# Masked cross-attention, output projection, layer norms and Hadamard-rotated gated feed-forward

A Trainium2 kernel in raw Bass, and a series of changes to it. Each change is traced through the code, then its result is given.

Four stages run in turn: `prepare` makes keys, values and queries, `attention` forms exponentials and weighted sums, `project` applies the output projection and the norms, and `ffn` applies a gated feed-forward. Most operands of the large products are split into a high F32R part, written by a scalar Copy, and a low part, written by a vector subtract, and `split_product` adds three of the four cross products in PSUM. In each stage a `Block` gives every engine its own queue, and counting semaphores order the queues: each producer raises one on completion and each consumer waits for a count computed from batch, pass and chunk. Many buffers are reused by index modulo 2 or 4, and a second set of waits keeps a writer behind the last reader of its slot.

## The inputs

The reference program's inputs, by name, type and shape:

~~~text
x: float32 [4, 512, 512]
ctx_2048: float32 [4, 1601, 512]
mask_BxS2_ik0: int32 [4, 1601]
L0_xattn_Wq: float32 [512, 512]
L0_xattn_bq: float32 [512]
L0_xattn_Wk: float32 [512, 512]
L0_xattn_bk: float32 [512]
L0_xattn_Wv: float32 [512, 512]
L0_xattn_bv: float32 [512]
L0_xattn_Wo: float32 [512, 512]
L0_xattn_bo: float32 [512]
L0_xattn_ln_gamma: float32 [512]
L0_xattn_ln_beta: float32 [512]
L0_xattn_residual_scale: float32 []
L0_ffn_SU_ug: float32 [512]
L0_ffn_SU_dp: float32 [2048]
L0_ffn_Wscale_ug: float32 [4096]
L0_ffn_Wscale_dp: float32 [512]
L0_ffn_W_up: float32 [2048, 512]
L0_ffn_W_gate: float32 [2048, 512]
L0_ffn_W_down: float32 [512, 2048]
~~~

## The kernel

This version passes the check below. Parts that the changes do not touch are left out, as marked.

~~~python
import numpy as np
import concourse.bass as bass
from concourse import mybir
from contextlib import ExitStack
F32 = mybir.dt.float32
F32R = mybir.dt.float32r
I32 = mybir.dt.int32
ALU = mybir.AluOpType
ACT = mybir.ActivationFunctionType
B, S, H, T = 4, 512, 512, 1601
NH = 16
HD = H // NH
INTER = 2048
P = 128
HC = H // P
ST = S // P
TT = -(-T // P)
TLAST = T - (TT - 1) * P
TE = T + T % 2
TP = TT * P
LOW = float(np.float32(np.exp(-50.0)))
HIGH = float(np.float32(np.exp(50.0)))
EPS = 1e-5
PAIRS = B * NH // 2
class Mem:
    def __init__(self, nc, stack, prefix):
        self.nc, self.stack, self.prefix = nc, stack, prefix
    def sb(self, name, shape, dt=F32):
        return self.stack.enter_context(self.nc.sbuf_tensor(f"{self.prefix}_{name}", shape, dt))
    def ps(self, name, shape, dt=F32):
        return self.stack.enter_context(self.nc.psum_tensor(f"{self.prefix}_{name}", shape, dt))
    def sem(self, name):
        return self.stack.enter_context(self.nc.semaphore(f"{self.prefix}_{name}"))
    def sems(self, name, n):
        return [self.sem(f"{name}{i}") for i in range(n)]
NORM_STEPS = ST + 11
def row_moments(nc, dve, src, src_wait, step, base, ve_done, root_done, call, m):
# ... lines 38 to 44 left out
    v.tensor_tensor(m.mean[:], mean[:, 0], mean[:, 1], ALU.add).then_inc(step, 1)
    v.tensor_tensor(m.diff[:], mean[:, 0], mean[:, 1], ALU.subtract).then_inc(step, 1)
    v.tensor_tensor(m.ve[:], m2[:, 0], m2[:, 1], ALU.add).then_inc(step, 1)
    dve.wait_ge(step, base + ST + 3)
    v.tensor_scalar(m.mean[:], m.mean[:], 0.5, None, ALU.mult).then_inc(step, 1)
    v.scalar_tensor_tensor(m.diff[:], m.diff[:], 0.25, m.diff[:], ALU.mult, ALU.mult).then_inc(step, 1)
    v.tensor_scalar(m.ve[:], m.ve[:], 1.0 / H, EPS, ALU.mult, ALU.add).then_inc(step, 1)
    dve.wait_ge(step, base + ST + 6)
    v.tensor_tensor(m.ve[:], m.ve[:], m.diff[:], ALU.add).then_inc(ve_done, 1)
    dve.wait_ge(root_done, call + 1)
    v.reciprocal(m.inv[:], m.root[:]).then_inc(step, 1)
    dve.wait_ge(step, base + ST + 7)
    v.tensor_tensor(m.tmp[:], m.inv[:], m.inv[:], ALU.mult).then_inc(step, 1)
    dve.wait_ge(step, base + ST + 8)
    v.tensor_tensor(m.tmp[:], m.tmp[:], m.ve[:], ALU.mult).then_inc(step, 1)
    dve.wait_ge(step, base + ST + 9)
    v.tensor_scalar(m.tmp[:], m.tmp[:], -0.5, 1.5, ALU.mult, ALU.add).then_inc(step, 1)
    dve.wait_ge(step, base + ST + 10)
    v.tensor_tensor(m.inv[:], m.inv[:], m.tmp[:], ALU.mult).then_inc(step, 1)
    dve.wait_ge(step, base + ST + 11)
class Moments:
# ... lines 66 to 69 left out
def bcast(vec, n):
    return vec.rearrange("(o n) -> o n", o=1).to_broadcast([P, n])
def at_least(eng, sem, value):
    if not (isinstance(value, int) and value <= 0):
        eng.wait_ge(sem, value)
def split_product(nc, out, stationary, moving, chunks=HC, first=True, final=True):
    parts = [(c, a, z) for c in range(chunks) for a, z in ((0, 0), (0, 1), (1, 0))]
    for n, (c, a, z) in enumerate(parts):
        last = nc.tensor.matmul(out, stationary(a, c), moving(z, c),
                                start=first and n == 0, stop=final and n == len(parts) - 1)
    return last
def prepare(nc, io, scr):
    TILES = [3, 3, 3, TT - 9]
    FROM = [0, 3, 6, 9]
    WIDTH = [3 * P, 3 * P, 3 * P, TE - 9 * P]
    WMAX = max(WIDTH)
    NP = len(TILES)
    NORM, TRANS, QUERY = 1, 2, 3
    VD = 2 * HD + 2
    with ExitStack() as stack:
        m = Mem(nc, stack, "pp")
        ident = m.sb("ident", [P, P])
        wraw = [m.sb(f"wraw{i}", [P, HC, H]) for i in range(2)]
        wk, wv, wq = (m.sb(n, [P, 2, HC, H], F32R) for n in ("wk", "wv", "wq"))
        bk, bq = m.sb("bk", [P, HC]), m.sb("bq", [P, HC])
        raw = [m.sb(f"raw{i}", [P, HC, WMAX]) for i in range(2)]
        cs = [m.sb(f"cs{i}", [P, 2, HC, WMAX], F32R) for i in range(2)]
        kf = m.sb("kf", [P, HC, WMAX])
        ks = m.sb("ks", [P, 2, HC, WMAX], F32R)
        vf = [m.sb(f"vf{i}", [P, NH, HD]) for i in range(2)]
        vs = m.sb("vs", [P, NH, 4, VD], F32R)
        maski, maskf = m.sb("maski", [P, TE], I32), m.sb("maskf", [P, TE])
        mcoli, mcol = m.sb("mcoli", [P, TT], I32), m.sb("mcol", [P, TT])
        wcol = m.sb("wcol", [P, TT, 2], F32R)
        ones = m.sb("ones", [P, NH, 4, 2])
        xt = m.sb("xt", [P, ST, H])
        mo = Moments(m)
        xT = m.sb("xT", [P, 2, HC, S], F32R)
        qf = [m.sb(f"qf{i}", [P, S]) for i in range(2)]
        qs = [m.sb(f"qs{i}", [P, 2, S], F32R) for i in range(2)]
        kp = [m.ps(f"kp{i}", [P, WMAX]) for i in range(2)]
        vp = [m.ps(f"vp{i}", [P, NH, HD]) for i in range(2)]
        tp = [m.ps(f"tp{i}", [P, HC, P]) for i in range(2)]
        qp = [m.ps(f"qp{i}", [P, S]) for i in range(2)]
        consts_in, pads = m.sem("consts_in"), m.sem("pads")
        w_in, w_hi, w_lo = m.sems("w_in", 3), m.sem("w_hi"), m.sem("w_lo")
        raw_in = m.sems("raw_in", 2)
        mask_in, mask_done, weight_step, weight_done, wcol_done, wcopy_done = (m.sem(n) for n in (
            "mask_in", "mask_done", "weight_step", "weight_done", "wcol_done", "wcopy_done"))
        c_hi, c_lo = m.sem("c_hi"), m.sem("c_lo")
        k_done, kf_done, k_hi, k_lo, k_stored = (m.sem(n) for n in ("k_done", "kf_done", "k_hi", "k_lo", "k_stored"))
        v_done, vf_done, v_hi, v_lo, v_stored = (m.sem(n) for n in ("v_done", "vf_done", "v_hi", "v_lo", "v_stored"))
        x_in, norm_step, ve_done, root_done, xn_done, t_done, x_hi, x_lo = (m.sem(n) for n in (
            "x_in", "norm_step", "ve_done", "root_done", "xn_done", "t_done", "x_hi", "x_lo"))
        q_done, qf_done, q_hi, q_lo = (m.sem(n) for n in ("q_done", "qf_done", "q_hi", "q_lo"))
        q_stored = m.sems("q_stored", 2)
        V_DMAS = 5
        def over_batches(eng, batch):
            with eng.Fori(0, B - 1) as b:
                batch(b, False)
            batch(B - 1, True)
        with nc.Block() as block:
            @block.sync
            def _(sp):
                def weights(i, w):
                    sp.dma_start(wraw[i % 2][:], io[w].rearrange("(c p) n -> p c n", p=P)).then_inc(w_in[i], 16)
                def context(b, p):
                    t0 = FROM[p] * P
                    w = min(T - t0, WIDTH[p])
                    sp.dma_start(raw[p % 2][:, :, 0:w],
                                 io["ctxT"][b, :, t0:t0 + w].rearrange("(c p) t -> p c t", p=P)).then_inc(raw_in[p % 2], 16)
                weights(0, "wkT")
                for t, src in ((bk, "bk"), (bq, "bq"), (ident, "ident")):
                    sp.dma_start(t[:], io[src]).then_inc(consts_in, 16)
                weights(1, "wvT")
                sp.wait_ge(pads, 4)
                with sp.Fori(0, B) as b:
                    for p in range(NP):
                        sp.wait_ge(c_lo, b * NP + max(p - 1, 0))
                        context(b, p)
                        if p == 0:
                            sp.wait_ge(mask_done, b)
                            sp.wait_ge(weight_step, b)
                            row = io["mask"][b].rearrange("(o t) -> o t", o=1)
                            sp.dma_start(maski[:, 0:T], row.to_broadcast([P, T])).then_inc(mask_in, 16)
                            sp.dma_start(mcoli[:, 0:TT - 1], io["mask"][b, 0:(TT - 1) * P].rearrange("(n p) -> p n", p=P),
                                         allow_slow_non_contiguous=True).then_inc(mask_in, 16)
                            sp.dma_start(mcoli[0:TLAST, TT - 1:TT], io["mask"][b, (TT - 1) * P:T].rearrange("(p o) -> p o", o=1),
                                         allow_slow_non_contiguous=True).then_inc(mask_in, 16)
                        if p == 1:
                            sp.wait_ge(t_done, b * ST)
                            sp.dma_start(xt[:], io["x"][b].rearrange("(n p) h -> p n h", p=P)).then_inc(x_in, 16)
            @block.gpsimd
            def _(pool):
                nc.gpsimd.memset(maski[:, T - 1:TE], 0).then_inc(pads, 1)
                nc.gpsimd.memset(mcoli[:], 0).then_inc(pads, 1)
                nc.gpsimd.memset(ones[:], 1.0).then_inc(pads, 1)
                nc.gpsimd.memset(raw[(NP - 1) % 2][:, :, WMAX - 1:WMAX], 0.0).then_inc(pads, 1)
                pool.wait_ge(w_lo, 1)
                pool.dma_start(wraw[0][:], io["wqT"].rearrange("(c p) n -> p c n", p=P)).then_inc(w_in[2], 16)
                with pool.Fori(0, B) as b:
                    for p in range(NP):
                        n, t = TILES[p], FROM[p]
                        if p == 0:
                            pool.wait_ge(wcol_done, 2 * b + 2)
                            pool.wait_ge(pads, 4)
                        pool.wait_ge(v_stored, (b * V_DMAS + p) * 16)
                        both = wcol[:, t:t + n].bitcast(F32).unsqueeze(1).to_broadcast([P, NH, n, 2])
                        nc.gpsimd.tensor_tensor(vs[:, :, 0:n, 2 * HD:VD], both, ones[:, :, 0:n], ALU.mult).then_inc(wcopy_done, 1)
                        pool.wait_ge(wcopy_done, b * NP + p + 1)
                        pool.wait_ge(v_lo, b * TT + t + n)
                        full = min(n, TT - 1 - t)
                        dst = scr["v"][b].rearrange("h p t w -> p h t w")
                        pool.dma_start(dst[:, :, t:t + full], vs[:, :, 0:full].bitcast(F32)).then_inc(v_stored, 16)
                        if full < n:
                            pool.dma_start(dst[0:TLAST, :, TT - 1], vs[0:TLAST, :, full].bitcast(F32)).then_inc(v_stored, 16)
                pool.wait_ge(v_stored, B * V_DMAS * 16)
            @block.scalar
            def _(act):
                def weights(i, w):
                    act.wait_ge(w_in[i], 16)
                    nc.scalar.activation(w[:, 0], wraw[i % 2][:], ACT.Copy).then_inc(w_hi, 1)
                def context(b, p):
                    w = WIDTH[p]
                    act.wait_ge(raw_in[p % 2], b * (NP // 2 * 16) + (p // 2 + 1) * 16)
                    nc.scalar.activation(cs[p % 2][:, 0, :, 0:w], raw[p % 2][:, :, 0:w], ACT.Copy).then_inc(c_hi, 1)
                def batch(b, final):
                    for p in range(NP):
                        w = WIDTH[p]
                        if p + 1 < NP:
                            context(b, p + 1)
                        elif not final:
                            context(b + 1, 0)
# ... lines 203 to 226 left out
                        for n in range(TILES[p]):
# ... lines 228 to 236 left out
                            act.wait_ge(vf_done, i + 1)
                            nc.scalar.activation(vs[0:rows, :, n, 0:HD], vf[t % 2][0:rows], ACT.Copy).then_inc(v_hi, 1)
                        act.wait_ge(k_hi, (b * NP + p) * HC + HC)
                        act.wait_ge(k_lo, (b * NP + p) * HC + HC)
# ... lines 241 to 253 left out
            def _(dve):
                def weights(i, w):
                    dve.wait_ge(w_hi, i + 1)
                    nc.vector.tensor_tensor(w[:, 1], wraw[i % 2][:], w[:, 0].bitcast(F32), ALU.subtract).then_inc(w_lo, 1)
                def context(b, p):
                    w = WIDTH[p]
                    dve.wait_ge(c_hi, b * NP + p + 1)
                    nc.vector.tensor_tensor(cs[p % 2][:, 1, :, 0:w], raw[p % 2][:, :, 0:w],
                                            cs[p % 2][:, 0, :, 0:w].bitcast(F32), ALU.subtract).then_inc(c_lo, 1)
                def masks(b):
                    dve.wait_ge(mask_in, b * 48 + 48)
                    nc.vector.tensor_scalar(maskf[:], maski[:], 0.5, None, ALU.is_gt).then_inc(mask_done, 1)
                    dve.wait_ge(vf_done, b * TT)
                    dve.wait_ge(wcopy_done, b * NP)
                    nc.vector.tensor_scalar(mcol[:], mcoli[:], 0.5, None, ALU.is_gt).then_inc(weight_step, 1)
                    dve.wait_ge(weight_step, b + 1)
                    nc.vector.tensor_scalar(mcol[:], mcol[:], 1.0 - LOW, LOW, ALU.mult, ALU.add).then_inc(weight_done, 1)
                    dve.wait_ge(weight_done, b + 1)
                    nc.vector.tensor_copy(wcol[:, :, 0], mcol[:]).then_inc(wcol_done, 1)
                    dve.wait_ge(wcol_done, 2 * b + 1)
                    nc.vector.tensor_tensor(wcol[:, :, 1], mcol[:], wcol[:, :, 0].bitcast(F32), ALU.subtract).then_inc(wcol_done, 1)
                    dve.wait_ge(mask_done, b + 1)
                def key_lo(b, p, k):
                    w = WIDTH[p]
                    dve.wait_ge(k_hi, (b * NP + p) * HC + k + 1)
                    nc.vector.tensor_tensor(ks[:, 1, k, 0:w], kf[:, k, 0:w], ks[:, 0, k, 0:w].bitcast(F32),
                                            ALU.subtract).then_inc(k_lo, 1)
                def batch(b, final):
                    masks(b)
                    for p in range(NP):
# ... lines 284 to 288 left out
                        if p == NORM:
                            row_moments(nc, dve, xt, lambda j: dve.wait_ge(x_in, b * 16 + 16) if j == 0 else None,
                                        norm_step, b * NORM_STEPS, ve_done, root_done, b, mo)
                            for j in range(ST):
                                nc.vector.tensor_scalar(xt[:, j], xt[:, j], mo.mean[:, j:j + 1], mo.inv[:, j:j + 1],
                                                        ALU.subtract, ALU.mult).then_inc(xn_done, 1)
                        for k in range(HC):
                            dve.wait_ge(k_done, (b * NP + p) * HC + k + 1)
                            nc.vector.scalar_tensor_tensor(kf[:, k, 0:w], kp[k % 2][:, 0:w], bk[:, k:k + 1],
                                                           maskf[:, FROM[p] * P:FROM[p] * P + w],
                                                           ALU.add, ALU.mult).then_inc(kf_done, 1)
                            if k:
                                key_lo(b, p, k - 1)
                            if p == TRANS:
                                dve.wait_ge(x_hi, b * ST + k + 1)
                                cols = slice(k * P, (k + 1) * P)
                                nc.vector.tensor_tensor(xT[:, 1, :, cols], tp[k % 2][:], xT[:, 0, :, cols].bitcast(F32),
                                                        ALU.subtract).then_inc(x_lo, 1)
                            if p == QUERY:
                                dve.wait_ge(q_done, b * HC + k + 1)
# ... lines 309 to 311 left out
                                nc.vector.tensor_tensor(qs[k % 2][:, 1], qf[k % 2][:], qs[k % 2][:, 0].bitcast(F32),
                                                        ALU.subtract).then_inc(q_lo, 1)
                        key_lo(b, p, HC - 1)
                        for n in range(TILES[p]):
# ... lines 316 to 318 left out
                            nc.vector.tensor_tensor(vs[0:rows, :, n, HD:2 * HD], vf[t % 2][0:rows],
                                                    vs[0:rows, :, n, 0:HD].bitcast(F32), ALU.subtract).then_inc(v_lo, 1)
                weights(0, wk)
                context(0, 0)
# ... lines 323 to 362 left out
def attention(nc, io, scr):
    GROUPS = [3, 2, 3, 3, 2]
    FROM = [0, 3, 5, 8, 11]
    SPLIT = [True, False, True, True, False]
    NG = len(GROUPS)
    PG = 2 * NG
    GMAX = max(GROUPS)
    NSC = 2
    AHEAD = 3
    FULL = TT - 1
    SCALE = 1.0 / float(np.sqrt(HD))
    VD = 2 * HD + 2
    SLOT = {g: i for i, g in enumerate(g for g in range(PG) if SPLIT[g % NG])}
    with ExitStack() as stack:
# ... lines 377 to 391 left out
        NS = len(SLOT)
        IC = INTER // P
        STAGES = IC.bit_length() - 1
        wd = [m.sb(f"wd{i}", [P, IC, H // 2]) for i in range(2)]
        with nc.Block() as block:
            @block.sync
            def _(sp):
                def load(n, j):
                    h = n * 2 + j
                    at_least(sp, scores_done[j], n * NG)
                    for rep in range(2):
                        for half in range(2):
                            r = (rep * 2 + half) * HD
                            sp.dma_start(kst[j][r:r + HD, 0:TE].bitcast(F32), scr["k4"][half, h]).then_inc(kq_in[j], 16)
                            r = (half * 2 + rep) * HD
                            sp.dma_start(qst[j][r:r + HD].bitcast(F32), scr["q4"][half, h]).then_inc(kq_in[j], 16)
                    at_least(sp, values_done[j], n * NG)
                    sp.dma_start(vst[j][:, 0:FULL].bitcast(F32), scr["v4"][h, :, 0:FULL]).then_inc(v_in[j], 16)
                    sp.dma_start(vst[j][0:TLAST, FULL].bitcast(F32), scr["v4"][h, 0:TLAST, FULL]).then_inc(v_in[j], 16)
                def store(n, j):
                    h = n * 2 + j
                    sp.wait_ge(acc_read[j], n + 1)
                    sp.dma_start(scr["c4"][0, h], ob[j][0:HD]).then_inc(stored[j], 16)
                    sp.dma_start(scr["c4"][1, h], ob[j][HD:2 * HD]).then_inc(stored[j], 16)
                    sp.dma_start(scr["sum4"][:, h], ob[j][2 * HD:VD]).then_inc(stored[j], 16)
                sp.wait_ge(pads, 2)
                for j in range(2):
                    load(0, j)
                with sp.Fori(1, PAIRS) as n:
                    for j in range(2):
                        load(n, j)
                        store(n - 1, j)
                for j in range(2):
                    store(PAIRS - 1, j)
                    sp.wait_ge(stored[j], 48 * PAIRS)
            @block.gpsimd
            def _(pool):
                for j in range(2):
                    nc.gpsimd.memset(kst[j][:, TE:TP].bitcast(F32), 0.0).then_inc(pads, 1)
                for half in range(2):
                    cols = slice(half * (H // 2), (half + 1) * (H // 2))
                    base = half * 2 * STAGES
                    if half:
                        pool.wait_ge(fly, base)
                        pool.wait_ge(fly_out, 16)
                    pool.dma_start(wd[0][:], io["wdT"].rearrange("(c p) n -> p c n", p=P)[:, :, cols]).then_inc(fly_in, 16)
                    pool.wait_ge(fly_in, 16 * (half + 1))
                    for s in range(STAGES):
                        src, dst = wd[s % 2], wd[(s + 1) % 2]
                        z = 1 << s
                        si = src[:].rearrange("p (a two z) n -> p a two (z n)", two=2, z=z)
                        di = dst[:].rearrange("p (a two z) n -> p a two (z n)", two=2, z=z)
                        if s:
                            pool.wait_ge(fly, base + 2 * s)
                        nc.gpsimd.tensor_tensor(di[:, :, 0], si[:, :, 0], si[:, :, 1], ALU.add).then_inc(fly, 1)
                        nc.gpsimd.tensor_tensor(di[:, :, 1], si[:, :, 0], si[:, :, 1], ALU.subtract).then_inc(fly, 1)
                    pool.wait_ge(fly, base + 2 * STAGES)
                    pool.dma_start(scr["wdb"][:, :, cols], wd[STAGES % 2][:]).then_inc(fly_out, 16)
                pool.wait_ge(fly_out, 32)
            @block.scalar
            def _(act):
                with act.Fori(0, PAIRS) as n:
                    for g in range(PG):
                        size = GROUPS[g % NG]
                        act.wait_ge(scores_done[g // NG], n * NG + g % NG + 1)
                        if SPLIT[g % NG]:
                            act.wait_ge(p_lo, n * NS)
                        else:
                            act.wait_ge(values_done[g // NG], n * NG)
                        nc.scalar.activation(probs[g][:], sc[g % NSC][:, 0:size], ACT.Exp, scale=SCALE).then_inc(exp_done, 1)
                        if g and g - 1 in SLOT:
                            k = g - 1
                            act.wait_ge(clip_done, n * PG + k + 1)
                            act.wait_ge(values_done[k // NG], n * NG)
                            nc.scalar.activation(parts[SLOT[k]][:, 0], probs[k][:], ACT.Copy).then_inc(p_hi, 1)
            @block.vector
            def _(dve):
                def collect(n, j):
                    dve.wait_ge(values_done[j], (n + 1) * NG)
                    dve.wait_ge(stored[j], n * 48)
                    nc.vector.tensor_copy(ob[j][:], acc[j][:]).then_inc(acc_read[j], 1)
                def pair(n, first):
                    for g in range(PG):
                        dve.wait_ge(exp_done, n * PG + g + 1)
                        nc.vector.tensor_scalar(probs[g][:], probs[g][:], LOW, HIGH, ALU.max, ALU.min).then_inc(clip_done, 1)
                        if g and g - 1 in SLOT:
                            k = g - 1
                            part = parts[SLOT[k]]
                            dve.wait_ge(p_hi, n * NS + SLOT[k] + 1)
                            nc.vector.tensor_tensor(part[:, 1], probs[k][:], part[:, 0].bitcast(F32), ALU.subtract).then_inc(p_lo, 1)
                        if g == AHEAD and not first:
                            collect(n - 1, 1)
                        if g == NG + AHEAD:
                            collect(n, 0)
                pair(0, True)
                with dve.Fori(1, PAIRS) as n:
                    pair(n, False)
                collect(PAIRS - 1, 1)
            @block.tensor
            def _(pe):
                def scores(n, g):
                    j, k = g // NG, g % NG
                    if k == 0:
                        pe.wait_ge(kq_in[j], (n + 1) * 128)
                    at_least(pe, exp_done, n * PG + g - NSC + 1)
                    for i in range(GROUPS[k]):
# ... lines 498 to 501 left out
                def values(n, g):
# ... lines 503 to 506 left out
                    if g in SLOT:
                        pe.wait_ge(p_lo, n * NS + SLOT[g] + 1)
                    else:
                        pe.wait_ge(clip_done, n * PG + g + 1)
# ... lines 511 to 522 left out
                def pair(n, final):
                    for g in range(PG):
                        if g + AHEAD < PG:
                            scores(n, g + AHEAD)
                        elif not final:
                            scores(n + 1, g + AHEAD - PG)
                        values(n, g)
# ... lines 530 to 534 left out
def project(nc, io, scr):
    IC = INTER // P
    with ExitStack() as stack:
# ... lines 538 to 545 left out
        SUMS = B * NH * S // P
# ... lines 547 to 567 left out
        CONSTS = 10
# ... lines 569 to 572 left out
        with nc.Block() as block:
            @block.sync
            def _(sp):
                def heads(b):
                    sp.wait_ge(c_lo, b * HC)
                    for t, half in ((ca, 0), (cb, 1)):
                        sp.dma_start(t[:], scr["c"][half, b].rearrange("(c p) s -> p c s", p=P)).then_inc(ab_in, 16)
                    for c in range(HC):
                        src = scr["rec"][b, 4 * c:4 * c + 4].unsqueeze(1).to_broadcast([4, HD, S])
                        sp.dma_start(rb[:, c], src).then_inc(r_in, 16)
                def rows(b):
                    sp.wait_ge(x1_done, b * ST)
                    sp.dma_start(xt[:], io["x"][b].rearrange("(n p) h -> p n h", p=P)).then_inc(x_in, 16)
                sp.dma_start(sums[:], scr["sum"].rearrange("z (p f) -> p z f", p=P)).then_inc(sum_in, 16)
                sp.dma_start(wraw[:], io["woT"].rearrange("(c p) n -> p c n", p=P)).then_inc(w_in, 16)
                for t, src in ((ident, io["ident"]), (had, io["had"]), (bv, io["bv"]), (su, io["su_ug"]),
                               (su_dp, io["su_dp"]), (rs, bcast(io["rs"], 1)), (bo, bcast(io["bo"], H)),
                               (gamma, bcast(io["gamma"], H)), (beta, bcast(io["beta"], H)), (wsc, bcast(io["ws_dp"], H))):
                    sp.dma_start(t[:], src).then_inc(consts_in, 16)
                sp.wait_ge(rec_step, 2)
                sp.dma_start(scr["rec"].rearrange("b h s -> (b h s)").rearrange("(p f) -> p f", p=P), recip[:]).then_inc(rec_out, 16)
                sp.wait_ge(rec_out, 16)
                with sp.Fori(0, B) as b:
                    heads(b)
                    rows(b)
                sp.dma_start(wd[:], scr["wdb"]).then_inc(wd_in, 16)
            @block.gpsimd
            def _(pool):
                def join(b):
                    pool.wait_ge(ab_in, b * 32 + 32)
                    nc.gpsimd.tensor_tensor(ca[:], ca[:], cb[:], ALU.add).then_inc(ab_done, 1)
                def rows(b):
                    pool.wait_ge(x_in, b * 16 + 16)
                    nc.gpsimd.tensor_tensor(xt[:], xt[:], beta[:].unsqueeze(1).to_broadcast([P, ST, H]), ALU.add).then_inc(beta_done, 1)
                def batch(b, final):
                    if not final:
                        join(b + 1)
                    pool.wait_ge(x1_done, b * ST + ST)
                    pool.dma_start(scr["x1"][b], x1[:]).then_inc(x1_stored, 16)
                    if not final:
                        rows(b + 1)
                    for half, sem in enumerate((xs_hi, xs_lo)):
                        pool.wait_ge(sem, b * HC + HC)
                        pool.dma_start(scr["xs"][b, half], xs[:, half].bitcast(F32)).then_inc(xs_stored, 16)
                join(0)
                pool.wait_ge(consts_in, 16 * CONSTS)
                rows(0)
                over_batches(pool, batch)
                pool.wait_ge(x1_stored, B * 16)
                pool.wait_ge(xs_stored, B * 32)
                for c in range(IC):
                    pool.wait_ge(wd_lo, c + 1)
                    pool.dma_start(scr["wd"][:, c], wds[:, c % 4].bitcast(F32)).then_inc(wd_stored[c % 4], 16)
                for i in range(4):
                    pool.wait_ge(wd_stored[i], 4 * IC)
            @block.scalar
            def _(act):
                def front(b):
                    for c in range(HC):
                        act.wait_ge(c_done, b * HC + c + 1)
                        if c == 0:
                            act.wait_ge(o_done, b * ST)
                        nc.scalar.activation(cs[:, 0, c], ca[:, c], ACT.Copy).then_inc(c_hi, 1)
                def batch(b, final):
                    for r in range(2):
                        act.wait_ge(ve_done, 2 * b + r + 1)
                        nc.scalar.activation(mo.root[:], mo.ve[:], ACT.Sqrt).then_inc(root_done, 1)
                    if not final:
                        front(b + 1)
                    for c in range(HC):
                        act.wait_ge(t_done, b * HC + c + 1)
                        nc.scalar.activation(xT[:, c], tp[c][:], ACT.Copy, scale=su[:, c:c + 1]).then_inc(xT_done, 1)
                    for c in range(HC):
                        act.wait_ge(rot_done, b * HC + c + 1)
                        if c == 0:
                            act.wait_ge(xs_stored, b * 32)
                        nc.scalar.activation(xs[:, 0, c], tp[c][:], ACT.Copy).then_inc(xs_hi, 1)
                act.wait_ge(w_in, 16)
                nc.scalar.activation(wo[:, 0], wraw[:], ACT.Copy).then_inc(w_hi, 1)
                front(0)
                act.wait_ge(rs_step, 5)
                over_batches(act, batch)
                for c in range(IC):
                    act.wait_ge(wdf_done, c + 1)
                    if c >= 4:
                        act.wait_ge(wd_stored[c % 4], 16 * (c // 4))
                    nc.scalar.activation(wds[:, c % 4, 0], wdf[:, c % 2], ACT.Copy).then_inc(wd_hi, 1)
            @block.vector
            def _(dve):
                def front(b):
                    dve.wait_ge(r_in, (b + 1) * 16 * HC)
                    dve.wait_ge(ab_done, b + 1)
                    for c in range(HC):
                        nc.vector.tensor_tensor(ca[:, c], ca[:, c], rb[:, c], ALU.mult).then_inc(c_done, 1)
                    for c in range(HC):
                        dve.wait_ge(c_hi, b * HC + c + 1)
                        nc.vector.tensor_tensor(cs[:, 1, c], ca[:, c], cs[:, 0, c].bitcast(F32), ALU.subtract).then_inc(c_lo, 1)
                def norm(b, r, src, src_ready, dst, done):
                    row_moments(nc, dve, src, lambda j: dve.wait_ge(src_ready, b * ST + j + 1), norm_step,
                                (2 * b + r) * NORM_STEPS, ve_done, root_done, 2 * b + r, mo)
                    for j in range(ST):
                        nc.vector.tensor_scalar(dst[:, j], src[:, j], mo.mean[:, j:j + 1], mo.inv[:, j:j + 1],
                                                ALU.subtract, ALU.mult).then_inc(done, 1)
                def batch(b, final):
                    for j in range(ST):
                        dve.wait_ge(o_done, b * ST + j + 1)
                        nc.vector.scalar_tensor_tensor(d[:, j], op[j][:], rs[:, 0:1], bo[:], ALU.mult, ALU.add).then_inc(d_done, 1)
                    norm(b, 0, d, d_done, d, n_done)
                    for j in range(ST):
                        dve.wait_ge(n_done, b * ST + j + 1)
                        nc.vector.tensor_tensor(d[:, j], d[:, j], gamma[:], ALU.mult).then_inc(g_done, 1)
                    dve.wait_ge(beta_done, b + 1)
                    dve.wait_ge(x1_stored, b * 16)
# ... lines 686 to 692 left out
                    for dst, src, ax in ((xR, xT, "p (two z) s -> p two z s"), (xT, xR, "p (z two) s -> p two z s")):
                        si, di = src[:].rearrange(ax, two=2), dst[:].rearrange(ax, two=2)
                        for k, alu in enumerate((ALU.add, ALU.subtract)):
                            nc.vector.tensor_tensor(di[:, k], si[:, 0], si[:, 1], alu).then_inc(fly, 1)
                        dve.wait_ge(fly, b * 4 + (2 if dst is xR else 4))
                    for c in range(HC):
                        dve.wait_ge(xs_hi, b * HC + c + 1)
                        nc.vector.tensor_tensor(xs[:, 1, c], tp[c][:], xs[:, 0, c].bitcast(F32), ALU.subtract).then_inc(xs_lo, 1)
                def split_down(c):
                    dve.wait_ge(wd_hi, c + 1)
                    nc.vector.tensor_tensor(wds[:, c % 4, 1], wdf[:, c % 2], wds[:, c % 4, 0].bitcast(F32),
                                            ALU.subtract).then_inc(wd_lo, 1)
                dve.wait_ge(sum_in, 16)
                nc.vector.tensor_tensor(sums[:, 0], sums[:, 0], sums[:, 1], ALU.add).then_inc(rec_step, 1)
                dve.wait_ge(rec_step, 1)
                nc.vector.reciprocal(recip[:], sums[:, 0]).then_inc(rec_step, 1)
                dve.wait_ge(w_hi, 1)
                nc.vector.tensor_tensor(wo[:, 1], wraw[:], wo[:, 0].bitcast(F32), ALU.subtract).then_inc(w_lo, 1)
                dve.wait_ge(consts_in, 16 * CONSTS)
                nc.vector.tensor_copy(bvb[:], bv[:].unsqueeze(2).to_broadcast([P, HC, P])).then_inc(bvb_done, 1)
                nc.vector.tensor_scalar(rs[:], rs[:], 0.0, 0.3, ALU.max, ALU.min).then_inc(rs_step, 1)
                nc.vector.tensor_scalar(su[:], su[:], 1.0 / float(np.sqrt(H)), None, ALU.mult).then_inc(rs_step, 1)
                nc.vector.tensor_scalar(wsc[:], wsc[:], 1.0 / float(np.sqrt(INTER)), None, ALU.mult).then_inc(rs_step, 1)
                dve.wait_ge(bias_done, 1)
                nc.vector.tensor_tensor(bo[:], tp[0][:], bo[:], ALU.add).then_inc(rs_step, 1)
                dve.wait_ge(rs_step, 4)
                nc.vector.tensor_scalar(bo[:], bo[:], rs[:, 0:1], None, ALU.mult).then_inc(rs_step, 1)
                dve.wait_ge(rs_step, 5)
                front(0)
                over_batches(dve, batch)
                for c in range(IC):
                    dve.wait_ge(wrot_done, c + 1)
                    if c >= 2:
                        dve.wait_ge(wd_lo, c - 1)
                    nc.vector.scalar_tensor_tensor(wdf[:, c % 2], tp[c % 4][:], su_dp[:, c:c + 1], wsc[:],
                                                   ALU.mult, ALU.mult).then_inc(wdf_done, 1)
                    if c:
                        split_down(c - 1)
                split_down(IC - 1)
            @block.tensor
            def _(pe):
                def out_proj(b, tiles):
                    for j in tiles:
                        if j == 0:
                            pe.wait_ge(c_lo, b * HC + HC)
                            pe.wait_ge(d_done, b * ST)
                        split_product(nc, op[j][:], lambda t, c: cs[:, t, c, j * P:(j + 1) * P],
                                      lambda t, c: wo[:, t, c, :]).then_inc(o_done, 1)
                def batch(b, final):
                    pe.wait_ge(xn_done, b * ST + ST)
                    pe.wait_ge(xs_lo, b * HC)
                    for c in range(HC):
                        for j in range(ST):
                            last = nc.tensor.transpose(tp[c][:, j * P:(j + 1) * P], d[:, j, c * P:(c + 1) * P], ident[:])
                        last.then_inc(t_done, 1)
                    if not final:
                        out_proj(b + 1, (0, 1))
                    pe.wait_ge(fly, b * 4 + 4)
# ... lines 751 to 769 left out
def ffn(nc, io, scr, out):
    IC = 2
    GR = INTER // (IC * P)
    UN = B * IC
    with ExitStack() as stack:
# ... lines 775 to 802 left out
        with nc.Block() as block:
            @block.sync
            def _(sp):
                def load(g, k):
                    at_least(sp, ug_lo, g * 2)
                    for i, w in enumerate(("upT", "gateT")):
                        src = io[w].rearrange("(c p) n -> p c n", p=P)
                        sp.dma_start(ugr[:, i], src[:, :, bass.ds(g * IC * P, IC * P)]).then_inc(ug_in, 16)
                    at_least(sp, down_done, (g - 1) * UN)
                    sp.dma_start(wds[k][:].bitcast(F32), scr["wd"][:, bass.ds(g * IC, IC)]).then_inc(wd_in[k], 16)
                    sp.dma_start(scale[k][:], io["ws_ug"][:, :, bass.ds(g * IC, IC)]).then_inc(wd_in[k], 16)
                load(0, 0)
                for b in range(B):
                    sp.dma_start(xs[:, :, b].bitcast(F32), scr["xs"][b].rearrange("t p c s -> p t c s")).then_inc(xs_in[b], 16)
                sp.dma_start(x1[:], scr["x1"].rearrange("b p n h -> p b n h")).then_inc(x1_in, 16)
                load(1, 1)
                with sp.Fori(1, GR // 2) as i:
                    for k in range(2):
                        load(i * 2 + k, k)
                for b in range(B):
                    sp.wait_ge(y_read, ((GR - 1) * B + b + 1) * ST)
                    sp.dma_start(out[b].rearrange("(n p) h -> p n h", p=P), x1[:, b]).then_inc(out_stored, 16)
                sp.wait_ge(out_stored, B * 16)
            @block.scalar
            def _(act):
                def split_weights(g, k):
                    act.wait_ge(ug_in, (g + 1) * 32)
                    at_least(act, gate_done, (g - 1) * UN)
                    for i in range(2):
                        nc.scalar.activation(ugs[k][:, i, 0], ugr[:, i], ACT.Copy).then_inc(ug_hi, 1)
                def group(g, k, final):
                    act.wait_ge(wd_in[k], (g - k) * 16 + 32)
                    for u in range(UN):
                        n = g * UN + u
                        if u == 2 and not final:
                            split_weights(g + 1, 1 - k)
                        act.wait_ge(gate_done, n + 1)
                        at_least(act, hf_done, n - 1)
                        nc.scalar.activation(silu[u % 2][:], gp[u % 2][:], ACT.Silu,
                                             scale=scale[k][:, 1, u % IC:u % IC + 1]).then_inc(silu_done, 1)
                        act.wait_ge(hf_done, n + 1)
                        at_least(act, down_done, n - 1)
                        nc.scalar.activation(hs[u % 2][:, 0], hf[u % 2][:], ACT.Copy).then_inc(h_hi, 1)
                split_weights(0, 0)
                in_pairs(act, group)
            @block.vector
            def _(dve):
                def split_weights(g, k):
                    dve.wait_ge(ug_hi, (g + 1) * 2)
                    for i in range(2):
                        nc.vector.tensor_tensor(ugs[k][:, i, 1], ugr[:, i], ugs[k][:, i, 0].bitcast(F32),
                                                ALU.subtract).then_inc(ug_lo, 1)
                def accumulate(g, b):
                    dve.wait_ge(down_done, (g * B + b + 1) * IC)
                    if isinstance(g, int) and g == 0:
                        if b == 0:
                            dve.wait_ge(x1_in, 16)
                    else:
                        dve.wait_ge(y_read, ((g - 1) * B + b + 1) * ST)
                    for j in range(ST):
                        nc.vector.tensor_tensor(x1[:, b, j], yp[j][:], x1[:, b, j], ALU.add).then_inc(y_read, 1)
                def group(g, k, final):
                    dve.wait_ge(wd_in[k], (g - k) * 16 + 32)
                    for u in range(UN):
                        n = g * UN + u
                        if u == 2 and not final:
                            split_weights(g + 1, 1 - k)
                        dve.wait_ge(silu_done, n + 1)
                        at_least(dve, h_hi, n - 1)
                        nc.vector.scalar_tensor_tensor(hf[u % 2][:], up[u % 2][:], scale[k][:, 0, u % IC:u % IC + 1],
                                                       silu[u % 2][:], ALU.mult, ALU.mult).then_inc(hf_done, 1)
                        dve.wait_ge(h_hi, n + 1)
                        nc.vector.tensor_tensor(hs[u % 2][:, 1], hf[u % 2][:], hs[u % 2][:, 0].bitcast(F32),
                                                ALU.subtract).then_inc(h_lo, 1)
                        if u % IC == 0:
                            if u:
                                accumulate(g, u // IC - 1)
                            elif not (isinstance(g, int) and g == 0):
                                accumulate(g - 1, B - 1)
                split_weights(0, 0)
                in_pairs(dve, group)
                accumulate(GR - 1, B - 1)
# ... lines 885 to 917 left out
def build(nc, io, out):
    def scratch(name, shape, dt=F32):
        return nc.dram_tensor(f"scr_{name}", shape, dt).ap()
# ... lines 921 to 945 left out
def kernel(**inputs):
# ... lines 947 to 967 left out
    io = {k[3:]: nc.dram_tensor(k, v.shape, mybir.dt.from_np(v.dtype), kind="ExternalInput").ap()
          for k, v in arrays.items()}
    out = nc.dram_tensor("out", (B, S, H), F32, kind="ExternalOutput").ap()
# ... lines 971 to 974 left out
~~~

## The check

Each version is built for the chip and then run in the instruction-level simulator with its race detector on. The run must end, and the outputs must be finite and agree with the reference within bounds. A version can fail by a data race (a PSUM bank conflict among them), a semaphore race, a deadlock, NaN or inf, wrong values, a read of memory that it has not written, or a refusal by the build. The simulator fills memory that was never written with NaN and refuses most reads of bytes that still belong to an earlier tile.

## Change 1, to the kernel above

~~~diff
--- before.py
+++ after.py
@@ -101,7 +101,6 @@
         maski, maskf = m.sb("maski", [P, TE], I32), m.sb("maskf", [P, TE])
         mcoli, mcol = m.sb("mcoli", [P, TT], I32), m.sb("mcol", [P, TT])
         wcol = m.sb("wcol", [P, TT, 2], F32R)
-        ones = m.sb("ones", [P, NH, 4, 2])
         xt = m.sb("xt", [P, ST, H])
         mo = Moments(m)
         xT = m.sb("xT", [P, 2, HC, S], F32R)
@@ -142,7 +141,7 @@
                 for t, src in ((bk, "bk"), (bq, "bq"), (ident, "ident")):
                     sp.dma_start(t[:], io[src]).then_inc(consts_in, 16)
                 weights(1, "wvT")
-                sp.wait_ge(pads, 4)
+                sp.wait_ge(pads, 3)
                 with sp.Fori(0, B) as b:
                     for p in range(NP):
                         sp.wait_ge(c_lo, b * NP + max(p - 1, 0))
@@ -163,7 +162,6 @@
             def _(pool):
                 nc.gpsimd.memset(maski[:, T - 1:TE], 0).then_inc(pads, 1)
                 nc.gpsimd.memset(mcoli[:], 0).then_inc(pads, 1)
-                nc.gpsimd.memset(ones[:], 1.0).then_inc(pads, 1)
                 nc.gpsimd.memset(raw[(NP - 1) % 2][:, :, WMAX - 1:WMAX], 0.0).then_inc(pads, 1)
                 pool.wait_ge(w_lo, 1)
                 pool.dma_start(wraw[0][:], io["wqT"].rearrange("(c p) n -> p c n", p=P)).then_inc(w_in[2], 16)
@@ -172,10 +170,10 @@
                         n, t = TILES[p], FROM[p]
                         if p == 0:
                             pool.wait_ge(wcol_done, 2 * b + 2)
-                            pool.wait_ge(pads, 4)
                         pool.wait_ge(v_stored, (b * V_DMAS + p) * 16)
-                        both = wcol[:, t:t + n].bitcast(F32).unsqueeze(1).to_broadcast([P, NH, n, 2])
-                        nc.gpsimd.tensor_tensor(vs[:, :, 0:n, 2 * HD:VD], both, ones[:, :, 0:n], ALU.mult).then_inc(wcopy_done, 1)
+                        nc.gpsimd.tensor_copy(vs[:, :, 0:n, 2 * HD:VD],
+                                              wcol[:, t:t + n].unsqueeze(1).to_broadcast([P, NH, n, 2]).bitcast(F32)
+                                              ).then_inc(wcopy_done, 1)
                         pool.wait_ge(wcopy_done, b * NP + p + 1)
                         pool.wait_ge(v_lo, b * TT + t + n)
                         full = min(n, TT - 1 - t)
~~~

The change drops `ones` and its memset, fills the weight columns of `vs` by a `tensor_copy` from a broadcast, bitcast `wcol`, lowers the sync wait on `pads` to 3 and removes the gpsimd one. Two things are to be checked: whether the bitcast after `to_broadcast` yields the same elements as before, and whether the remaining `pads` wait covers every memset whose bytes are later loaded or read.

`wcol` is `[P, TT, 2]` in F32R, so `wcol[:, t:t + n]` holds n by 2 elements per partition, and `unsqueeze(1)` with `to_broadcast` adds a dimension of NH = 16 with step 0. F32R and F32 are both 4 bytes wide, so `bitcast(F32)` changes no step or count on either side of the broadcast. The vector already rounded the values to F32R when it wrote `wcol`, and a copy yields what a product with 1.0 yields. `pool.wait_ge(wcol_done, 2 * b + 2)` still covers both vector writes.

Three memsets now raise `pads`: `maski`, `mcoli` and column 449 of `raw[1]`. No wait precedes them on the gpsimd queue, so `sp.wait_ge(pads, 3)` is met, and only when all three are complete. Mask and context loads are issued after it. In batch 0 the vector reads the masks once `mask_in` is 48, and the scalar reads column 449 once `raw_in[1]` is 32; those loads alone raise both. The gpsimd copy touches only `wcol` and `vs`, so it needs no `pads` wait.

Verdict: it passes the check.

Result: the version passed the check.

## Change 2, on top of change 1

~~~diff
--- before.py
+++ after.py
@@ -101,6 +101,7 @@
         maski, maskf = m.sb("maski", [P, TE], I32), m.sb("maskf", [P, TE])
         mcoli, mcol = m.sb("mcoli", [P, TT], I32), m.sb("mcol", [P, TT])
         wcol = m.sb("wcol", [P, TT, 2], F32R)
+        ones = m.sb("ones", [P, NH, 4, 2])
         xt = m.sb("xt", [P, ST, H])
         mo = Moments(m)
         xT = m.sb("xT", [P, 2, HC, S], F32R)
@@ -721,7 +722,7 @@
                 for c in range(IC):
                     dve.wait_ge(wrot_done, c + 1)
                     if c >= 2:
-                        dve.wait_ge(wd_lo, c - 1)
+                        dve.wait_ge(wd_hi, c - 1)
                     nc.vector.scalar_tensor_tensor(wdf[:, c % 2], tp[c % 4][:], su_dp[:, c:c + 1], wsc[:],
                                                    ALU.mult, ALU.mult).then_inc(wdf_done, 1)
                     if c:
~~~

The change declares an SBUF tensor `ones` in `prepare` again and makes the vector wait before `wdf[:, c % 2]` is rewritten in `project` name `wd_hi` instead of `wd_lo`. Two things are to be checked: whether the `split_down` subtract of chunk `c - 2` has finished reading `wdf` before that rewrite, and whether `ones` fits in SBUF with no instruction reading it unwritten.

At c = 2 the vector rewrites `wdf[:, 0]`, the slot of chunk 0. Just ahead on its queue stands `split_down(0)`, issued at c = 1: it waits for `wd_hi` at 1, reads `wdf[:, 0]` and raises `wd_lo`. The changed line waits for `wd_hi` at c - 1 = 1, a count that the subtract itself needed before it started. That count comes from the scalar Copy of chunk 0, which waited for `wdf_done` at 1, so it vouches for the vector's queue only up to the write of chunk 0.

Queue order does not close the gap. The Trainium skill's VectorE page says that the flush between two ops is no data-visibility fence and that a next op which is not held starts earlier. The other wait there, on `wrot_done`, is for `tp[c % 4]`, which the subtract does not touch. The rewrite is therefore unordered against the subtract's read.

`ones` is 16 x 4 x 2 elements of 4 bytes, 512 bytes per partition, and the printed kernel declares the same tensor in the same place. For `ones` the diff adds a declaration and no reader, and the copy into `vs` reads `wcol`. That part is harmless; the race on `wdf` decides.

Verdict: it fails with a data race.

Result: the version failed with a data race.

~~~text
RaceCondition: Single-core race (core 0)
WRITE(pr_wdf) without proper synchronization with prior op READ(pr_wdf) which is DVE instruction #1207, but this WRITE is only synchronized with DVE instructions through #1205.
Prior Instruction I-3087 : DVE TensorTensor wait:S[pr_wd_hi]>=1 out=[dt.float32r@pr_wds_set+512:[[4096, 128], [1, 512]]] in=[dt.float32@pr_wdf_set:[[1024, 128], [1, 512]], dt.float32@pr_wds_set:[[4096, 128], [1, 512]]] op=AluOpType.subtract  update:S[pr_wd_lo]++1
[cut]
~~~

## Change 3, to the kernel above

~~~diff
--- before.py
+++ after.py
@@ -723,7 +723,7 @@
                 for c in range(IC):
                     dve.wait_ge(wrot_done, c + 1)
                     if c >= 2:
-                        dve.wait_ge(wd_lo, c - 1)
+                        dve.wait_ge(wd_hi, c - 1)
                     nc.vector.scalar_tensor_tensor(wdf[:, c % 2], tp[c % 4][:], su_dp[:, c:c + 1], wsc[:],
                                                    ALU.mult, ALU.mult).then_inc(wdf_done, 1)
                     if c:
~~~

The change makes the vector wait that precedes the rewrite of `wdf[:, c % 2]` in `project` name `wd_hi` in place of `wd_lo`, with the same count. Two things are to be checked: whether the scalar Copy of chunk `c - 2` has finished reading `wdf` before that rewrite, and whether the `split_down` subtract of the same chunk has finished reading it too.

The last scalar loop of `project` waits for `wdf_done` at c + 1, copies `wdf[:, c % 2]` into `wds[:, c % 4, 0]` and raises `wd_hi` once per chunk. At c = 2 the vector waits for `wd_hi` at 1, which is the completed Copy of chunk 0. That reader of `wdf[:, 0]` is finished before the rewrite, and the same count holds for every later c.

The slot has a second reader, `split_down(c - 2)`, which signals the end of its read on `wd_lo`. Around c = 2 the vector queue holds the write of chunk 0, the write of chunk 1, the subtract of chunk 0, then the write of chunk 2 into `wdf[:, 0]`. The subtract also waits for `wd_hi` at 1, so the changed wait is already met when the subtract begins. Through the Copy, that count reaches back only to the write of chunk 0.

The Trainium skill's VectorE page calls the flush between ops no data-visibility fence and lets an op that is not held start earlier, so queue position supplies no order, and the wait on `wrot_done` is for `tp[c % 4]`, which the subtract does not touch. The write of chunk 2 races with the subtract's read of `wdf[:, 0]`.

Verdict: it fails with a data race.

Result: the version failed with a data race.

~~~text
RaceCondition: Single-core race (core 0)
WRITE(pr_wdf) without proper synchronization with prior op READ(pr_wdf) which is DVE instruction #1207, but this WRITE is only synchronized with DVE instructions through #1205.
Prior Instruction I-3089 : DVE TensorTensor wait:S[pr_wd_hi]>=1 out=[dt.float32r@pr_wds_set+512:[[4096, 128], [1, 512]]] in=[dt.float32@pr_wdf_set:[[1024, 128], [1, 512]], dt.float32@pr_wds_set:[[4096, 128], [1, 512]]] op=AluOpType.subtract  update:S[pr_wd_lo]++1
[cut]
~~~
